# A change to a kernel

A Trainium2 kernel in Tile for eight cores. Each change is traced through the code before it is run; then its result is given, and at the end why.

## The inputs

From the reference program:

~~~python
kernel_name = 'mk_seq_postln_d1_jaxref_r8_6734e9'
~~~

The reference program's inputs, by name, type and shape, before any split over the cores:

~~~text
L0_attn_x: bfloat16 [8, 256, 128]
L0_attn_Wq: bfloat16 [128, 128]
L0_attn_bq: bfloat16 [128]
L0_attn_Wk: bfloat16 [128, 8]
L0_attn_bk: bfloat16 [8]
L0_attn_Wv: bfloat16 [128, 8]
L0_attn_bv: bfloat16 [8]
L0_attn_Wo: bfloat16 [128, 128]
L0_attn_bo: bfloat16 [128]
L0_ffn_g1: bfloat16 [128]
L0_ffn_g2: bfloat16 [128]
L0_ffn_wq: bfloat16 [128, 1024]
L0_ffn_wk: bfloat16 [128, 256]
L0_ffn_wv: bfloat16 [128, 256]
L0_ffn_wo: bfloat16 [1024, 128]
L0_ffn_router_w: bfloat16 [128, 8]
L0_ffn_router_b: bfloat16 [8]
L0_ffn_w1: bfloat16 [8, 128, 256]
L0_ffn_w2: bfloat16 [8, 128, 256]
L0_ffn_w3: bfloat16 [8, 256, 128]
~~~

## The kernel

This version passes the check below. Parts that the changes do not touch are left out, as marked.

~~~python
import numpy as np
import concourse.bass as bass
import concourse.tile as tile
from concourse import mybir
F32 = mybir.dt.float32
F32R = mybir.dt.float32r
BF = mybir.dt.bfloat16
U32 = mybir.dt.uint32
ALU = mybir.AluOpType
ACTF = mybir.ActivationFunctionType
AX = mybir.AxisListType
def input_shard_spec():
    return {"L0_attn_x": (("core_a", "core_b", "hbm"), None, None)}
def _tables():
    t = np.arange(256, dtype=np.float32)
    fr = (1.0 / 10000.0 ** (np.arange(0, 8, 2, dtype=np.float32) / np.float32(8))).astype(np.float32)
    ang = (t[:, None] * fr[None, :]).astype(np.float32)
    s1, c1 = np.sin(ang), np.cos(ang)
    C1 = np.concatenate([c1, -c1], 1).reshape(2, 128, 8).transpose(1, 0, 2).reshape(128, 16)
    S1 = np.concatenate([s1, s1], 1).reshape(2, 128, 8).transpose(1, 0, 2).reshape(128, 16)
    th = (10000.0 ** (-np.arange(0, 64, 2, dtype=np.float32) / 64)).astype(np.float32)
    tk = np.outer(t, th).astype(np.float32)
# ... lines 23 to 25 left out
    iota = np.tile(np.arange(8, dtype=np.float32)[None], (128, 1))
    return np.ascontiguousarray(np.concatenate([C1, S1, iota], 1).astype(np.float32)), np.ascontiguousarray(
        np.concatenate([C2, S2], 1).astype(np.float32)
    )
def kernel(tc, ins, outs):
    nc = tc.nc
    out = outs[0]
    A = {k[8:]: v for k, v in ins.items() if k.startswith("L0_attn_")}
# ... lines 34 to 39 left out
    PE, ACT, DVE, POOL = mybir.EngineType.PE, mybir.EngineType.Activation, mybir.EngineType.DVE, mybir.EngineType.Pool
    NV = 128
    with ExitStack() as es:
        cp = es.enter_context(tc.sbuf_pool(name="const", bufs=1))
        wk_ = es.enter_context(tc.sbuf_pool(name="work", bufs=1))
        ppool = es.enter_context(tc.sbuf_pool(name="pp", bufs=4))
        psS = es.enter_context(tc.psum_pool(name="psS", bufs=2))
        psm = es.enter_context(tc.psum_pool(name="psm", bufs=1))
        tiles = {}
        def T(shape, dt, name):
            if name not in tiles:
                tiles[name] = wk_.tile(shape, dt, name=name)
            return tiles[name]
        def bank(i, shape, dt=F32, name="sm"):
            return psm.tile(shape, dt, tag="b%d" % i, name="%s_b%d" % (name, i))
        es.enter_context(tc.manual_schedule(engines={PE, ACT, DVE, POOL}))
        warmt = cp.tile([128, 512], BF, name="warmt")
        nc.vector.memset(warmt[:], 0.0)
        wps = bank(3, [128, 512], name="warm")
        def warm(n, cols=512):
            for _ in range(n):
                nc.tensor.matmul(wps[:, 0:cols], lhsT=warmt[:, 0:128], rhs=warmt[:, 0:cols], start=True, stop=True)
        x_sb = cp.tile([128, 2, 128], BF, name="x_sb")
        nc.sync.dma_start(out=x_sb[:], in_=A["x"].rearrange("o (q p) c -> p (o q) c", p=128))
        wall = cp.tile([128, 144], BF, name="wall")
        ball = cp.tile([1, 144], BF, name="ball")
# ... lines 66 to 68 left out
        idf = cp.tile([128, 128], F32, name="idf")
        idb = cp.tile([128, 128], BF, name="idb")
        onesb = cp.tile([128, 128], BF, name="onesb")
        nc.gpsimd.memset(idf[:], 0.0)
        nc.gpsimd.affine_select(out=idb[:], in_=idf[:], pattern=[[-1, 128]], compare_op=ALU.not_equal, fill=1.0, base=0, channel_multiplier=1)
        nc.gpsimd.dma_start(out=ball[:, 0:128], in_=A["bq"][:].unsqueeze(0))
        nc.gpsimd.dma_start(out=ball[:, 128:136], in_=A["bk"][:].unsqueeze(0))
        nc.gpsimd.dma_start(out=ball[:, 136:144], in_=A["bv"][:].unsqueeze(0))
        nc.gpsimd.affine_select(out=idf[:], in_=idf[:], pattern=[[-1, 128]], compare_op=ALU.not_equal, fill=1.0, base=0, channel_multiplier=1)
        nc.vector.memset(onesb[:], 1.0)
        sc_sb = cp.tile([128, 40], F32, name="sc_sb")
# ... lines 80 to 83 left out
        wo1 = cp.tile([128, 128], BF, name="wo1")
        nc.sync.dma_start(out=wo1[:], in_=A["Wo"][:, :])
        bob = cp.tile([128, 128], BF, name="bob")
        nc.sync.dma_start(out=bob[:], in_=A["bo"][:].partition_broadcast(128))
        g1 = cp.tile([128, 1], BF, name="g1")
        nc.sync.dma_start(out=g1[:], in_=Fi["g1"][:].unsqueeze(1))
        wk2 = cp.tile([128, 256], BF, name="wk2")
        nc.sync.dma_start(out=wk2[:], in_=Fi["wk"][:, :])
        wq2 = cp.tile([128, 1024], BF, name="wq2")
        nc.sync.dma_start(out=wq2[:], in_=Fi["wq"][:, :])
        tab2 = cp.tile([128, 2, 256], F32, name="tab2")
        nc.sync.dma_start(out=tab2[:], in_=ropec_d[:, :].rearrange("p (a t) -> p a t", a=2))
        wv2 = cp.tile([128, 256], BF, name="wv2")
        nc.sync.dma_start(out=wv2[:], in_=Fi["wv"][:, :])
        wo2 = cp.tile([128, 8, 128], BF, name="wo2")
        nc.sync.dma_start(out=wo2[:], in_=Fi["wo"].rearrange("(k p) d -> p k d", p=128))
        g2 = cp.tile([128, 1], BF, name="g2")
        nc.sync.dma_start(out=g2[:], in_=Fi["g2"][:].unsqueeze(1))
        g2b16 = cp.tile([128, 128], BF, name="g2b16")
        g2b = cp.tile([128, 128], F32, name="g2b")
        nc.sync.dma_start(out=g2b16[:], in_=Fi["g2"][:].partition_broadcast(128))
        rw_b = cp.tile([128, 8], BF, name="rw_b")
        nc.sync.dma_start(out=rw_b[:], in_=Fi["router_w"][:, :])
        rbb = cp.tile([128, 8], BF, name="rbb")
        nc.sync.dma_start(out=rbb[:], in_=Fi["router_b"][:].partition_broadcast(128))
        pid = nc.sync.partition_id()
        rmask = cp.tile([1, 8], F32, name="rmask_sb")
        nc.sync.dma_start(out=rmask[:], in_=rmask_d[bass.ds(pid, 1), :])
        rmb = cp.tile([1, 8, 128], BF, name="rmb")
        w1 = cp.tile([128, 8, 256], BF, name="w1")
        nc.sync.dma_start(out=w1[:], in_=Fi["w1"].rearrange("e d h -> d e h"))
        w2 = cp.tile([128, 8, 256], BF, name="w2")
        nc.sync.dma_start(out=w2[:], in_=Fi["w2"].rearrange("e d h -> d e h"))
        w3 = cp.tile([128, 8, 2, 128], BF, name="w3")
        nc.sync.dma_start(out=w3[:], in_=Fi["w3"].rearrange("e (c p) d -> p e c d", p=128))
        utri = cp.tile([128, 128], BF, name="utri")
        ustr = cp.tile([128, 128], BF, name="ustr")
        nc.gpsimd.affine_select(out=utri[:], in_=onesb[:], pattern=[[1, 128]], compare_op=ALU.is_ge, fill=0.0, base=0, channel_multiplier=-1)
        nc.gpsimd.affine_select(out=ustr[:], in_=onesb[:], pattern=[[1, 128]], compare_op=ALU.is_gt, fill=0.0, base=0, channel_multiplier=-1)
        vst = wk_.tile([128, 2, NV], F32R, name="vst")
        vf = wk_.tile([128, 2, 8], F32, name="vf")
# ... lines 125 to 127 left out
        xT = wk_.tile([128, 2, 128], BF, name="xT")
# ... lines 129 to 132 left out
        R = wk_.tile([128, 2, 17, 8], F32, name="R")
        Rb = wk_.tile([128, 2, 17, 8], F32, name="Rb")
        pq = bank(1, [128, 2, 144])
        for q in range(2):
            nc.tensor.matmul(pq[:, q, :], lhsT=xT[:, q, :], rhs=wall[:], start=True, stop=False)
            nc.tensor.matmul(pq[:, q, :], lhsT=onesb[0:1, :], rhs=ball[:], start=False, stop=True)
        warm(4)
        qk = pq[:, :, 0:136].rearrange("p q (h d) -> p q h d", d=8)
# ... lines 141 to 145 left out
        Q32 = wk_.tile([128, 2, 16, 4, 8], BF, name="Q32")
        K32 = wk_.tile([128, 2, 4, 4, 8], BF, name="K32")
# ... lines 148 to 152 left out
        nc.vector.tensor_copy(kv[:, :, :, 0, :], rk)
        nc.vector.tensor_tensor(out=kv[:, :, :, 1, :], in0=rk, in1=kv[:, :, :, 0, :], op=ALU.subtract)
        QT = wk_.tile([128, 4, 2, 128], BF, name="QT")
        KT = wk_.tile([128, 2, 128], BF, name="KT")
# ... lines 157 to 159 left out
        for q in range(2):
            nc.vector.tensor_tensor(out=Q32[:, q, :, 2:4, :], in0=rq[q], in1=Q32[:, q, :, 0:2, :], op=ALU.subtract)
        nc.scalar.copy(KT[:], pk[:])
        nc.vector.tensor_copy(vst[:, :, 0:8], vf[:])
        nc.vector.tensor_tensor(out=vst[:, :, 8:16], in0=vf[:], in1=vst[:, :, 0:8].bitcast(F32), op=ALU.subtract)
        pqts = [bank(1, [128, 2, 2, 128], BF, name="pqt"), bank(2, [128, 2, 2, 128], BF, name="pqt")]
        for j in range(4):
            for q in range(2):
                nc.tensor.transpose(pqts[j // 2][:, j % 2, q, :], Q32[:, q, 4 * j : 4 * j + 4].rearrange("p h a d -> p (h a d)"), idb[:])
        nc.vector.tensor_copy(QT[:, 0:1], pqts[0][:, 0:1])
        nc.scalar.copy(QT[:, 1:2], pqts[0][:, 1:2])
        nc.vector.tensor_copy(QT[:, 2:3], pqts[1][:, 0:1])
        nc.vector.tensor_copy(QT[:, 3:4], pqts[1][:, 1:2])
        wq2s = cp.tile([128, 1024], BF, name="wq2s")
        wk2s = cp.tile([128, 256], BF, name="wk2s")
        g1f = cp.tile([128, 1], F32, name="g1f")
        g2f = cp.tile([128, 1], F32, name="g2f")
        xb = wk_.tile([128, 2, 128], F32, name="xb")
        onesf = cp.tile([1, 128], F32, name="onesf")
        mhalf = cp.tile([128, 2, 1], F32, name="mhalf")
        v2h = wk_.tile([128, 2, 4, 66], F32R, name="v2h")
        nc.vector.memset(v2h[:, :, :, 64:66].bitcast(F32), 1.0)
        nc.vector.memset(mhalf[:], -0.5)
        nc.vector.memset(onesf[:], 1.0)
        def swap_copy(eng, dst, src, h, d):
            dv = dst.rearrange("p (h a d) -> p h a d", a=2, d=d)
            sv = src.rearrange("p (h a d) -> p h a d", a=2, d=d)
            eng.tensor_copy(dv[:, :, 0, :], sv[:, :, 1, :])
            eng.tensor_copy(dv[:, :, 1, :], sv[:, :, 0, :])
        R128 = float(np.sqrt(128.0))
        h2 = wk_.tile([128, 2, 129], F32, name="h2")
        nc.vector.memset(h2[:, :, 128:129], float(np.sqrt(128.0 * 1e-6)))
        iota1 = wk_.tile([128, 8], F32, name="iota1")
        ebase = cp.tile([128, 2, 1], F32, name="ebase")
        nc.vector.memset(ebase[:], float(np.e))
        one2 = cp.tile([128, 2, 1], F32, name="one2")
        mone2 = cp.tile([128, 2, 1], F32, name="mone2")
        o1 = wk_.tile([128, 2, 16, 8], F32, name="o1")
        o1w = wk_.tile([128, 2, 16, 16], F32, name="o1w")
        po = [bank(2, [128, 512]), bank(0, [128, 512])]
        def score_chunk(ps, lhs, rhs):
            for kb, lo, hi in ((0, 0, 256), (1, 256, 384)):
                for i in range(2):
                    nc.tensor.matmul(ps[:, i, lo:hi], lhsT=lhs(i, kb), rhs=rhs(i, kb), start=True, stop=True)
        def exp_mask(ps, scale):
            P = ppool.tile([128, 2, 384], F32R, name="P", tag="P")
            nc.scalar.activation(P[:], ps[:, :, 0:384], ACTF.Exp, scale=scale)
            for b in (0, 256):
                pv = P[:, :, b : b + 128]
                nc.gpsimd.affine_select(out=pv, in_=pv.bitcast(F32), pattern=[[0, 2], [1, 128]], compare_op=ALU.is_ge, fill=0.0, base=0, channel_multiplier=-1)
            return P
        Ps = {}
        for s in range(8 + 3):
            if s >= 3:
                P = Ps.pop(s - 3)
                for i in range(2):
                    h = 2 * (s - 3) + i
                    o_ = slice(18 * h, 18 * h + NV)
                    nc.tensor.matmul(po[0][:, o_], lhsT=P[:, i, 0:128], rhs=vst[:, 0, :], start=True, stop=True)
                    nc.tensor.matmul(po[1][:, o_], lhsT=P[:, i, 128:256], rhs=vst[:, 0, :], start=True, stop=False)
                    nc.tensor.matmul(po[1][:, o_], lhsT=P[:, i, 256:384], rhs=vst[:, 1, :], start=False, stop=True)
            if s < 8:
                ps = psS.tile([128, 2, 512], F32, tag="S", name="S")
                def lhs(i, kb, s=s):
                    r = 32 * ((2 * s + i) % 4)
                    return KT[r : r + 32, kb, :]
                def rhs(i, kb, s=s):
                    h = 2 * s + i
                    r = 32 * (h % 4)
                    return QT[r : r + 32, h // 4, kb:2, :].rearrange("p q t -> p (q t)")
                score_chunk(ps, lhs, rhs)
                Ps[s] = exp_mask(ps, float(1.0 / np.sqrt(8.0)))
            if s == 1:
                warm(4)
# ... lines 234 to 245 left out
        rec1 = wk_.tile([128, 2, 16, 1], F32, name="rec1")
# ... lines 247 to 251 left out
        for q in range(2):
            nc.vector.tensor_tensor(out=o1[:, q], in0=o1w[:, q, :, 0:8], in1=o1w[:, q, :, 8:16], op=ALU.add)
        def rsqrt(dst, src):
            nc.gpsimd.tensor_tensor(out=dst, in0=src, in1=mhalf[:], op=ALU.pow)
        def mid1(fast):
            o1h = T([128, 2, 128], BF, name="o1h")
            o1l = T([128, 2, 128], BF, name="o1l")
# ... lines 259 to 261 left out
            for q in range(2):
                nc.tensor.transpose(pots[q][:], o1[:, q].rearrange("p h d -> p (h d)"), idf[:])
                nc.scalar.copy(o1h[:, q], pots[q][:])
                nc.vector.tensor_tensor(out=o1l[:, q], in0=pots[q][:], in1=o1h[:, q], op=ALU.subtract)
            for q in range(2):
                nc.tensor.matmul(pas[:, q, :], lhsT=o1h[:, q, :], rhs=wo1[:], start=True, stop=False)
                nc.tensor.matmul(pas[:, q, :], lhsT=o1l[:, q, :], rhs=wo1[:], start=False, stop=True)
            if fast:
                warm(6)
# ... lines 271 to 288 left out
            for q in range(2):
                nc.vector.tensor_scalar(out=xn[:, q], in0=h1[:, q], scalar1=mv1[:, q, 0:1], scalar2=ms1[:, q, :], op0=ALU.subtract, op1=ALU.mult)
            pxs = [bank(1, [128, 128]), bank(2, [128, 128])]
            for q in range(2):
                nc.tensor.transpose(pxs[q][:], xn[:, q, :], idf[:])
                nc.scalar.mul(xnh[:, q], pxs[q][:], g1f[:])
                nc.vector.scalar_tensor_tensor(out=xnl[:, q], in0=pxs[q][:], scalar=g1f[:], in1=xnh[:, q], op0=ALU.mult, op1=ALU.subtract)
            if fast:
                warm(2)
            return h1, mv1, rs1, x1, x1p, xnh, xnl
        h1, mv1, rs1, x1, x1p, xnh, xnl = mid1(True)
        xh = xnh[:].rearrange("p q t -> p (q t)")
        xl = xnl[:].rearrange("p q t -> p (q t)")
        v2l = wk_.tile([128, 2, 4, 64], BF, name="v2l")
        v2f = wk_.tile([128, 2, 4, 64], F32, name="v2f")
        pab = [None]
        def proj(wp, wsw, pr=None):
            if pr is None:
                pr = bank(0, [128, 2, 256], name="proj")[:]
            for a, w in enumerate((wp, wsw)):
                nc.tensor.matmul(pr[:, a, :], lhsT=w, rhs=xh, start=True, stop=False)
                nc.tensor.matmul(pr[:, a, :], lhsT=w, rhs=xl, start=False, stop=True)
            return pr
        def rope2(pr, dst, eng=nc.vector):
            ab = ppool.tile([128, 2, 256], F32, name="ab", tag="ab")
            nc.vector.tensor_tensor(out=ab[:], in0=pr, in1=tab2[:], op=ALU.mult)
            eng.tensor_tensor(out=dst, in0=ab[:, 0, :], in1=ab[:, 1, :], op=ALU.add)
        def wcols(w, c):
            return w[:, 128 * c : 128 * c + 128]
        k2T = wk_.tile([128, 2, 256], F32, name="k2T")
        q2T = wk_.tile([128, 8, 256], F32, name="q2T")
        o2 = wk_.tile([128, 2, 16, 64], F32, name="o2")
        rec2 = wk_.tile([128, 2, 16, 1], F32, name="rec2")
        oTh = wk_.tile([128, 8, 256], BF, name="oTh")
        oTl = wk_.tile([128, 8, 256], BF, name="oTl")
        def x1_out():
            for q in range(2):
                nc.gpsimd.tensor_scalar(out=x1[:, q], in0=h1[:, q], scalar1=mv1[:, q, 0:1], scalar2=rs1[:, q, :], op0=ALU.subtract, op1=ALU.mult)
            for q in range(2):
                for b in range(2):
                    nc.sync.dma_start(out=x1p[64 * q : 64 * q + 64, b, :], in_=x1[b::2, q, :])
        k2h = wk_.tile([128, 2, 256], BF, name="k2h")
        k2l = wk_.tile([128, 2, 256], BF, name="k2l")
        q2h = wk_.tile([128, 8, 256], BF, name="q2h")
        q2l = wk_.tile([128, 8, 256], BF, name="q2l")
        fills = [psS.tile([128, 2, 2, 256], F32, tag="S", name="S") for _ in range(2)]
        pk0 = proj(wcols(wk2, 0), wcols(wk2s, 0), fills[0][:, 0])
        pq0 = proj(wcols(wq2, 0), wcols(wq2s, 0), fills[0][:, 1])
        rope2(pk0, k2T[:, 0, :], nc.gpsimd)
        pk1 = proj(wcols(wk2, 1), wcols(wk2s, 1), fills[1][:, 0])
        rope2(pq0, q2T[:, 0, :])
        pq1 = proj(wcols(wq2, 1), wcols(wq2s, 1))
        rope2(pk1, k2T[:, 1, :], nc.gpsimd)
        pv = bank(2, [128, 2, 256])
        for q in range(2):
            nc.tensor.matmul(pv[:, q, :], lhsT=xnh[:, q, :], rhs=wv2[:], start=True, stop=False)
            nc.tensor.matmul(pv[:, q, :], lhsT=xnl[:, q, :], rhs=wv2[:], start=False, stop=True)
        rope2(pq1, q2T[:, 1, :])
        pvv = pv[:].rearrange("p q (h d) -> p q h d", h=4)
        nc.scalar.copy(v2h[:, :, :, 0:64], pvv)
        def pv_2(P, kvs):
            Pb = P[:].bitcast(BF).rearrange("p i (t two) -> p i t two", two=2)
            po2 = bank(1, [128, 2, 2, 66])
            for i in range(2):
                kvh = kvs[i]
                for q, blks in ((0, ((0, 0),)), (1, ((128, 0), (256, 1)))):
                    for n, (b, kb) in enumerate(blks):
                        nc.tensor.matmul(po2[:, q, i, :], lhsT=P[:, i, b : b + 128], rhs=v2h[:, kb, kvh, :], start=(n == 0), stop=False)
                    for n, (b, kb) in enumerate(blks):
                        nc.tensor.matmul(po2[:, q, i, 0:64], lhsT=Pb[:, i, b : b + 128, 1], rhs=v2l[:, kb, kvh, :], start=False, stop=(n == len(blks) - 1))
            return po2
        def scores3(ps, c):
            t = c % 2
            for kb, lo, hi in ((0, 0, 256), (1, 256, 384)):
                for n, (k_, q_) in enumerate(((k2h, q2h), (k2l, q2h), (k2h, q2l))):
                    for i in range(2):
                        r = slice(64 * i, 64 * i + 64)
                        nc.tensor.matmul(ps[:, i, lo:hi], lhsT=k_[r, t, 128 * kb : 128 * kb + 128], rhs=q_[r, c, 128 * kb : 256], start=(n == 0), stop=(n == 2))
        pacc = bank(3, [128, 2, 128], name="pacc")
        onescol = cp.tile([128, 1], F32, name="onescol")
        nc.vector.memset(onescol[:], 1.0)
        sfc = wk_.tile([128, 2, 32], F32, name="sfc")
        sfn = wk_.tile([128, 2], F32, name="sfn")
        def safe_count(n, r):
            rv = r[:].rearrange("p q h o -> p (q h o)")
            nc.vector.tensor_scalar(out=sfc[:, n], in0=rv, scalar1=1e-30, scalar2=None, op0=ALU.is_gt)
            nc.vector.scalar_tensor_tensor(out=sfc[:, n], in0=rv, scalar=1e25, in1=sfc[:, n], op0=ALU.is_lt, op1=ALU.mult, accum_out=sfn[:, n : n + 1])
        for c in range(0, 8 + 3):
            if c < 8:
                ps = psS.tile([128, 2, 512], F32, tag="S", name="S")
                if c < 2:
                    score_chunk(
                        ps,
                        lambda i, kb: k2T[64 * i : 64 * i + 64, c, 128 * kb : 128 * kb + 128],
                        lambda i, kb: q2T[64 * i : 64 * i + 64, c, 128 * kb : 256],
                    )
                else:
                    scores3(ps, c)
                if 2 <= c + 1 < 8:
                    nc.scalar.copy(q2h[:, c + 1], q2T[:, c + 1])
                Ps[c] = exp_mask(ps, 0.125)
            if c == 0:
                nc.scalar.copy(k2h[:], k2T[:])
                nc.vector.tensor_tensor(out=v2l[:], in0=pvv, in1=v2h[:, :, :, 0:64].bitcast(F32), op=ALU.subtract)
            if 2 <= c + 1 < 8:
                nc.vector.tensor_tensor(out=q2l[:, c + 1], in0=q2T[:, c + 1], in1=q2h[:, c + 1], op=ALU.subtract)
            if c + 2 < 8:
                rope2(proj(wcols(wq2, c + 2), wcols(wq2s, c + 2)), q2T[:, c + 2, :], nc.gpsimd)
            if c == 0:
                nc.vector.tensor_tensor(out=k2l[:], in0=k2T[:], in1=k2h[:], op=ALU.subtract)
            if c == 2:
                x1_out()
            d = c - 1
            if 0 <= d < 8:
                P = Ps.pop(d)
                po2 = pv_2(P, [(2 * d + i) % 4 for i in range(2)])
                rec = rec2[:, :, 2 * d : 2 * d + 2, :]
                nc.vector.reciprocal(rec, po2[:, :, :, 64:65])
                if d == 1:
                    safe_count(0, rec1)
                nc.vector.tensor_tensor(out=o2[:, :, 2 * d : 2 * d + 2, :], in0=po2[:, :, :, 0:64], in1=rec.to_broadcast([128, 2, 2, 64]), op=ALU.mult)
            d = c - 2
            if 0 <= d < 8:
                pt2 = bank(0 if d == 7 else 2, [128, 2, 128])
                for q in range(2):
                    nc.tensor.transpose(pt2[:, q, :], o2[:, q, 2 * d : 2 * d + 2, :].rearrange("p h d -> p (h d)"), idf[:])
                pf = pt2[:].rearrange("p q t -> p (q t)")
                nc.scalar.copy(oTh[:, d], pf)
                if d == 7:
                    safe_count(1, rec2)
                nc.vector.tensor_tensor(out=oTl[:, d], in0=pf, in1=oTh[:, d], op=ALU.subtract)
            d = c - 3
            if 0 <= d < 8:
                for j in range(2):
                    for n, src in enumerate((oTh, oTl)):
                        w = src[:, d].rearrange("p (t two) -> p two t", two=2)[:, j, :]
                        nc.tensor.matmul(pacc[:, j, :], lhsT=w, rhs=wo2[:, d, :], start=(d == 0 and j == 0 and n == 0), stop=(d == 7 and n == 1), skip_group_check=True)
            if d == 6:
                pfl = bank(1, [1, 1], name="pfl")
                for n in range(2):
                    nc.tensor.matmul(pfl[:], lhsT=sfn[:, n : n + 1], rhs=onescol[:], start=(n == 0), stop=(n == 1))
                flag = wk_.tile([1, 1], mybir.dt.int32, name="flag")
                nc.vector.tensor_scalar(out=flag[:], in0=pfl[:], scalar1=8192.0, scalar2=None, op0=ALU.is_lt)
        warm2 = [bank(1, [128, 512], name="warm2")]
        def warmb(n):
            for _ in range(n):
                nc.tensor.matmul(warm2[-1][:], lhsT=warmt[:, 0:128], rhs=warmt[:], start=True, stop=True)
        warmb(4)
        def true_max(lhs, rhs, scale):
            ps = psS.tile([128, 2, 512], F32, tag="S", name="S")
            for qb, kb, lo in ((0, 0, 0), (1, 0, 128), (1, 1, 256)):
                for i in range(2):
                    nc.tensor.matmul(ps[:, i, lo : lo + 128], lhsT=rhs(i, qb), rhs=lhs(i, kb), start=True, stop=True)
            X = T([128, 2, 384], F32, name="Xs")
            nc.scalar.copy(X[:], ps[:, :, 0:384])
            for b in (0, 256):
                xv = X[:, :, b : b + 128]
                nc.gpsimd.affine_select(out=xv, in_=xv, pattern=[[0, 2], [-1, 128]], compare_op=ALU.is_ge, fill=-3e38, base=0, channel_multiplier=1)
            nm = T([128, 2, 2], F32, name="nm")
            rng = (slice(0, 128), slice(128, 384))
            for qb in range(2):
                nc.vector.reduce_max(nm[:, :, qb : qb + 1], X[:, :, rng[qb]], axis=AX.X)
            nc.vector.tensor_scalar(out=nm[:], in0=nm[:], scalar1=-scale, scalar2=None, op0=ALU.mult)
            for i in range(2):
                for qb in range(2):
                    nc.scalar.activation(X[:, i, rng[qb]], X[:, i, rng[qb]], ACTF.Exp, scale=scale, bias=nm[:, i, qb : qb + 1])
            pt_ = psS.tile([128, 2, 512], F32, tag="S", name="S")
            for i in range(2):
                for b in (0, 128, 256):
                    nc.tensor.transpose(pt_[:, i, b : b + 128], X[:, i, b : b + 128], idf[:])
            P = ppool.tile([128, 2, 384], F32R, name="P", tag="P")
            nc.vector.tensor_copy(P[:], pt_[:, :, 0:384])
            return P
        def slow_attention():
            po_s = T([128, 2, 2, 18], F32, name="po_s")
            QTj = T([128, 2, 128], BF, name="QTj")
            with tc.For_i(0, 4, 1) as j:
                nc.vector.tensor_copy(QTj[:], QT[:, bass.ds(j, 1)].rearrange("p o q t -> p (o q) t"))
                for u in range(2):
                    P = true_max(
                        lambda i, kb: KT[32 * (2 * u + i) : 32 * (2 * u + i) + 32, kb, :],
                        lambda i, qb: QTj[32 * (2 * u + i) : 32 * (2 * u + i) + 32, qb, :],
                        float(1.0 / np.sqrt(8.0)),
                    )
                    pp_ = bank(2 * u, [128, 2, 2, 18], name="pp_")
                    for i in range(2):
                        nc.tensor.matmul(pp_[:, 0, i, :], lhsT=P[:, i, 0:128], rhs=vst[:, 0, 0:18], start=True, stop=True)
                        nc.tensor.matmul(pp_[:, 1, i, :], lhsT=P[:, i, 128:256], rhs=vst[:, 0, 0:18], start=True, stop=False)
                        nc.tensor.matmul(pp_[:, 1, i, :], lhsT=P[:, i, 256:384], rhs=vst[:, 1, 0:18], start=False, stop=True)
                    nc.vector.tensor_copy(po_s[:], pp_[:])
                    rc = T([128, 2, 2, 1], F32, name="rc_s")
                    nc.vector.reciprocal(rc[:], po_s[:, :, :, 16:17])
                    nc.vector.tensor_tensor(out=po_s[:, :, :, 0:8], in0=po_s[:, :, :, 0:8], in1=po_s[:, :, :, 8:16], op=ALU.add)
                    for i in range(2):
                        nc.vector.tensor_tensor(out=o1[:, :, bass.ds(j * 4 + (2 * u + i), 1), :].rearrange("p q o d -> p q (o d)"), in0=po_s[:, :, i, 0:8], in1=rc[:, :, i, :].to_broadcast([128, 2, 8]), op=ALU.mult)
            mid1(False)
            for u in range(2):
                rope2(proj(wcols(wk2, u), wcols(wk2s, u)), k2T[:, u, :])
            pv = bank(2, [128, 2, 256], name="pv_s")
            for q in range(2):
                nc.tensor.matmul(pv[:, q, :], lhsT=xnh[:, q, :], rhs=wv2[:], start=True, stop=False)
                nc.tensor.matmul(pv[:, q, :], lhsT=xnl[:, q, :], rhs=wv2[:], start=False, stop=True)
            pvv = pv[:].rearrange("p q (h d) -> p q h d", h=4)
            nc.scalar.copy(v2h[:, :, :, 0:64], pvv)
            nc.vector.tensor_tensor(out=v2l[:], in0=pvv, in1=v2h[:, :, :, 0:64].bitcast(F32), op=ALU.subtract)
            x1_out()
            hacc = T([128, 2, 128], F32, name="hacc")
            nc.vector.memset(hacc[:], 0.0)
            qt = T([128, 256], F32, name="qt_s")
            oc = T([128, 2, 2, 64], F32, name="oc_s")
            och = T([128, 256], BF, name="och_s")
            ocl = T([128, 256], BF, name="ocl_s")
            with tc.For_i(0, 4, 1) as j:
                for u in range(2):
                    w0 = bass.ds(j * 256 + 128 * u, 128)
                    rope2(proj(wq2[:, w0], wq2s[:, w0]), qt[:])
                    P = true_max(
                        lambda i, kb: k2T[64 * i : 64 * i + 64, u, 128 * kb : 128 * kb + 128],
                        lambda i, qb: qt[64 * i : 64 * i + 64, 128 * qb : 128 * qb + 128],
                        0.125,
                    )
                    po2 = pv_2(P, [(2 * u + i) % 4 for i in range(2)])
                    rc = T([128, 2, 2, 1], F32, name="rc_s")
                    nc.vector.reciprocal(rc[:], po2[:, :, :, 64:65])
                    nc.vector.tensor_tensor(out=oc[:], in0=po2[:, :, :, 0:64], in1=rc[:].to_broadcast([128, 2, 2, 64]), op=ALU.mult)
                    pt2 = bank(2, [128, 2, 128], name="pt2_s")
                    for q in range(2):
                        nc.tensor.transpose(pt2[:, q, :], oc[:, q].rearrange("p h d -> p (h d)"), idf[:])
                    pf = pt2[:].rearrange("p q t -> p (q t)")
                    nc.scalar.copy(och[:], pf)
                    nc.vector.tensor_tensor(out=ocl[:], in0=pf, in1=och[:], op=ALU.subtract)
                    pa = bank(0, [128, 2, 128], name="pa_s")
                    for jj in range(2):
                        for n, src in enumerate((och, ocl)):
                            w = src[:].rearrange("p (t two) -> p two t", two=2)[:, jj, :]
                            nc.tensor.matmul(pa[:, jj, :], lhsT=w, rhs=wo2[:, bass.ds(j * 2 + u, 1), :].rearrange("p o d -> p (o d)"), start=(n == 0), stop=(n == 1))
                    nc.vector.tensor_tensor(out=hacc[:], in0=hacc[:], in1=pa[:], op=ALU.add)
# ... lines 526 to 531 left out
        gdum = wk_.tile([1, 1], BF, name="gdum")
# ... lines 533 to 537 left out
        hTh = wk_.tile([128, 2, 128], BF, name="hTh")
        hTl = wk_.tile([128, 2, 128], BF, name="hTl")
        nc.scalar.mul(hTh[:], phs[:], g2f[:])
        sq = wk_.tile([128, 2, 129], F32, name="sq")
        ms2 = wk_.tile([128, 2, 1], F32, name="ms2")
        for q in range(2):
            nc.vector.scalar_tensor_tensor(out=sq[:, q], in0=h2[:, q], scalar=1.0, in1=h2[:, q], op0=ALU.mult, op1=ALU.mult, accum_out=ms2[:, q])
        rsqrt(ms2[:], ms2[:])
        nc.vector.scalar_tensor_tensor(out=hTl[:], in0=phs[:], scalar=g2f[:], in1=hTh[:], op0=ALU.mult, op1=ALU.subtract)
        pl = bank(2, [128, 2, 8], name="pl")
        for q in range(2):
            nc.tensor.matmul(pl[:, q, :], lhsT=hTh[:, q, :], rhs=rw_b[:], start=True, stop=False)
            nc.tensor.matmul(pl[:, q, :], lhsT=hTl[:, q, :], rhs=rw_b[:], start=False, stop=True)
        lg = wk_.tile([128, 2, 8], F32, name="lg")
        xf = wk_.tile([128, 2, 128], F32, name="xf")
        xfc = wk_.tile([128, 2, 128], BF, name="xfc")
        acc = wk_.tile([128, 2, 128], F32, name="acc")
        d01 = wk_.tile([128, 2, 1], F32, name="d01")
        e01 = wk_.tile([128, 2, 1], F32, name="e01")
        PT = nc.gpsimd.tensor_tensor
# ... lines 558 to 565 left out
        xfb = wk_.tile([128, 256], BF, name="xfb")
# ... lines 567 to 569 left out
        top = wk_.tile([128, 2, 8], F32, name="top")
        idx = wk_.tile([128, 2, 8], U32, name="idx")
        for q in range(2):
            nc.vector.max(top[:, q, :], lg[:, q, :])
        for q in range(2):
            nc.vector.max_index(idx[:, q, :], top[:, q, :], lg[:, q, :])
        PT(out=d01[:], in0=top[:, :, 1:2], in1=top[:, :, 0:1], op=ALU.subtract)
        PT(out=e01[:], in0=ebase[:], in1=d01[:], op=ALU.pow)
        idxf = wk_.tile([128, 2, 2], F32, name="idxf")
        nc.vector.tensor_copy(idxf[:], idx[:, :, 0:2])
        oh = wk_.tile([128, 2, 2, 8], BF, name="oh")
        iob = iota.unsqueeze(1).unsqueeze(1).to_broadcast([128, 2, 2, 8])
        nc.vector.tensor_tensor(out=oh[:], in0=idxf[:].unsqueeze(3).to_broadcast([128, 2, 2, 8]), in1=iob, op=ALU.is_equal)
        hb = wk_.tile([128, 8, 2, 256], BF, name="hb")
        ysb = wk_.tile([128, 8, 2, 128], BF, name="ysb")
        ubs = {}
        def uw(e):
            if e % 3 == 2:
                pu = [bank(1, [128, 512], name="U")[:], bank(3, [128, 512], name="U")[:]]
            else:
                t = psS.tile([128, 2, 512], F32, tag="S", name="U")
                pu = [t[:, 0, :], t[:, 1, :]]
            for c in range(2):
                for n, w in enumerate((w1, w2)):
                    nc.tensor.matmul(pu[n][:, 256 * c : 256 * c + 256], lhsT=w[:, e, 128 * c : 128 * c + 128], rhs=xfb[:], start=True, stop=True)
            return pu
        def um(e, pu):
            ub = ppool.tile([128, 512], F32, name="ub", tag="ub")
            nc.scalar.copy(ub[:], pu[0])
            nc.vector.tensor_tensor(out=ub[:], in0=ub[:], in1=pu[1], op=ALU.mult)
            ubs[e] = ub
        def gel(e):
            nc.scalar.activation(hb[:, e], ubs.pop(e)[:].rearrange("p (c t) -> p c t", c=2), ACTF.Gelu)
        yps = []
        def ym(e):
            if not yps:
                yps.append(bank(2, [128, 2, 2, 128], name="yp"))
            yp = yps[0][:, e % 2]
            for q in range(2):
                for c in range(2):
                    nc.tensor.matmul(yp[:, q, :], lhsT=hb[:, e, c, 128 * q : 128 * q + 128], rhs=w3[:, e, c, :], start=(c == 0), stop=(c == 1))
            return yp
        ohc = wk_.tile([128, 2, 2, 8], BF, name="ohc")
        nc.vector.tensor_tensor(out=ohc[:, :, 1, :], in0=oh[:, :, 0, :], in1=oh[:, :, 1, :], op=ALU.add)
# ... lines 614 to 616 left out
        pc = bank(2, [128, 16], name="pc")
        nc.tensor.matmul(pc[:], lhsT=onesb[:], rhs=ohf[0], start=True, stop=False)
        nc.tensor.matmul(pc[:], lhsT=onesb[:], rhs=ohf[1], start=False, stop=True)
        cnt = wk_.tile([1, 16], BF, name="cnt")
        nc.vector.tensor_copy(cnt[:], pc[0:1, :])
        pos = bank(0, [128, 2, 16], name="pos")
        skip = dict(skip_group_check=True)
        nc.tensor.matmul(pos[:].rearrange("p q f -> p (q f)"), lhsT=warmt[:, 0:128], rhs=warmt[:, 0:32], start=True, stop=False)
        nc.tensor.matmul(pos[:, 0, :], lhsT=utri[:], rhs=ohf[0], start=False, stop=False, **skip)
        nc.tensor.matmul(pos[:, 0, :], lhsT=ustr[:], rhs=ohf[1], start=False, stop=False, **skip)
        nc.tensor.matmul(pos[:, 1, :], lhsT=utri[:], rhs=ohf[0], start=False, stop=False, **skip)
        nc.tensor.matmul(pos[:, 1, :], lhsT=utri[:], rhs=ohf[1], start=False, stop=False, **skip)
        um(0, u0)
        u1 = uw(1)
        every = wk_.tile([1, 8, 16], BF, name="every")
# ... lines 632 to 634 left out
        NE = 6
        sc = wk_.tile([128, 2, 2], F32, name="sc")
        ohe = wk_.tile([128, 2, 2, 8], F32, name="ohe")
        em = wk_.tile([128, 2, 2, 8], F32, name="em")
        ak = wk_.tile([128, 2, 2], F32, name="ak")
        tm = wk_.tile([128, 2, 2], F32, name="tm")
        mm = wk_.tile([128, 2, 1], F32, name="mm")
        wy = wk_.tile([128, 2, 1], F32, name="wy")
        wx = wk_.tile([128, 2, 1], F32, name="wx")
        xw = wk_.tile([128, 2, 128], F32, name="xw")
        nwx = wk_.tile([128, 2, 1], F32, name="nwx")
        coef = wk_.tile([128, 2, 8], F32, name="coef")
        dg = wk_.tile([128, 2, NE, 128], BF, name="dg")
# ... lines 648 to 658 left out
        yc = None
        def route(n):
            if n == 0:
                for r in range(8):
                    nc.tensor.matmul(pos[:].rearrange("p q f -> p (q f)"), lhsT=rmb[:, r, :], rhs=every[:, r, :].unsqueeze(1).to_broadcast([1, 2, 16]), start=False, stop=(r == 7), **({} if r == 7 else skip))
                nc.vector.scalar_tensor_tensor(out=em[:].rearrange(f4), in0=pos[:].rearrange("p q f -> p (q f)"), scalar=256.0, in1=ohe[:].rearrange(f4), op0=ALU.is_lt, op1=ALU.mult)
            if n == 1:
# ... lines 666 to 680 left out
        for e in range(1, 9):
            if e + 1 < 8:
                um(e + 1, us.pop(e + 1))
            if e == 2:
                route(1)
# ... lines 686 to 706 left out
            if e == 8:
                yc = bank(0, [128, 2, 128], name="yc")
                for x in range(NE):
                    for q in range(2):
                        nc.tensor.matmul(yc[:, q, :], lhsT=dg[:, q, x, :], rhs=ysb[:, x, q, :], start=(x == 0 and q == 0), stop=False, skip_group_check=True)
                for q in range(2):
                    nc.tensor.matmul(yc[:, q, :], lhsT=idb[:], rhs=ysb[:, 6, q, :], start=False, stop=True, skip_group_check=True)
                for q in range(2):
                    nc.vector.scalar_tensor_tensor(out=acc[:, q], in0=yp[:, q, :], scalar=coef[:, q, 7:8], in1=acc[:, q], op0=ALU.mult, op1=ALU.add)
                for q in range(2):
                    nc.vector.tensor_tensor(out=acc[:, q], in0=acc[:, q], in1=yc[:, q], op=ALU.add)
        fin = wk_.tile([128, 2, 128], BF, name="fin")
        st3 = wk_.tile([128, 2, 6], F32, name="st3")
        mv3 = wk_.tile([128, 2, 2], F32, name="mv3")
        rs3 = wk_.tile([128, 2, 1], F32, name="rs3")
# ... lines 722 to 724 left out
        for q in range(2):
            nc.vector.tensor_scalar(out=rs3[:, q], in0=mv3[:, q, 1:2], scalar1=1e-5, scalar2=None, op0=ALU.add)
            nc.gpsimd.tensor_tensor(out=rs3[:, q], in0=rs3[:, q], in1=mhalf[:, q], op=ALU.pow)
        for q in range(2):
            nc.vector.tensor_scalar(out=fin[:, q], in0=acc[:, q], scalar1=mv3[:, q, 0:1], scalar2=rs3[:, q, :], op0=ALU.subtract, op1=ALU.mult)
        full = wk_.tile([128, 8, 256], BF, name="full")
        finv = fin[:].rearrange("p q d -> p (q d)")
        NP = 4
        W = 128 // NP
        parts = [full[W * n : W * n + W] for n in range(NP)]
        outv = out.rearrange("r (p two) d -> p r (two d)", two=2)
        with tc.collective(replica_groups=[list(range(8))], shared_outs=parts, sems=NP) as cc:
            for n in range(NP):
# ... lines 738 to 740 left out
        for n in range(NP):
            (nc.sync if n % 2 == 0 else nc.scalar).dma_start(out=outv[W * n : W * n + W], in_=parts[n])
~~~

## The check

Each version is built for the chip and then run in the instruction-level simulator with its race detector on. The run must end, and the outputs must be finite and agree with the reference within bounds. A version can fail by a data race, a semaphore race, a deadlock, NaN or inf, wrong values, a read of memory that it has not written, or a refusal by the build. The simulator fills memory that was never written with NaN and refuses most reads of bytes that still belong to an earlier tile. Tile gives a tile its slot at its first write; tiles of one tag take their slots in the order in which the code first writes them, while other ready work may be reordered; a deadlock over slots is found when the kernel is built.

## Change 1, to the kernel above

~~~diff
--- before.py
+++ after.py
@@ -177,8 +177,8 @@
         xb = wk_.tile([128, 2, 128], F32, name="xb")
         onesf = cp.tile([1, 128], F32, name="onesf")
         mhalf = cp.tile([128, 2, 1], F32, name="mhalf")
-        v2h = wk_.tile([128, 2, 4, 66], F32R, name="v2h")
-        nc.vector.memset(v2h[:, :, :, 64:66].bitcast(F32), 1.0)
+        v2h = wk_.tile([128, 2, 4, 66], BF, name="v2h")
+        nc.vector.memset(v2h[:, :, :, 64:66], 1.0)
         nc.vector.memset(mhalf[:], -0.5)
         nc.vector.memset(onesf[:], 1.0)
         def swap_copy(eng, dst, src, h, d):
@@ -201,12 +201,12 @@
             for kb, lo, hi in ((0, 0, 256), (1, 256, 384)):
                 for i in range(2):
                     nc.tensor.matmul(ps[:, i, lo:hi], lhsT=lhs(i, kb), rhs=rhs(i, kb), start=True, stop=True)
-        def exp_mask(ps, scale):
-            P = ppool.tile([128, 2, 384], F32R, name="P", tag="P")
+        def exp_mask(ps, scale, dt=F32R):
+            P = ppool.tile([128, 2, 384], dt, name="P", tag="P")
             nc.scalar.activation(P[:], ps[:, :, 0:384], ACTF.Exp, scale=scale)
             for b in (0, 256):
                 pv = P[:, :, b : b + 128]
-                nc.gpsimd.affine_select(out=pv, in_=pv.bitcast(F32), pattern=[[0, 2], [1, 128]], compare_op=ALU.is_ge, fill=0.0, base=0, channel_multiplier=-1)
+                nc.gpsimd.affine_select(out=pv, in_=pv if dt == F32 else pv.bitcast(F32), pattern=[[0, 2], [1, 128]], compare_op=ALU.is_ge, fill=0.0, base=0, channel_multiplier=-1)
             return P
         Ps = {}
         for s in range(8 + 3):
@@ -346,16 +346,23 @@
         rope2(pq1, q2T[:, 1, :])
         pvv = pv[:].rearrange("p q (h d) -> p q h d", h=4)
         nc.scalar.copy(v2h[:, :, :, 0:64], pvv)
-        def pv_2(P, kvs):
-            Pb = P[:].bitcast(BF).rearrange("p i (t two) -> p i t two", two=2)
+        def hi_bits(P):
+            return P[:].bitcast(BF).rearrange("p i (t two) -> p i t two", two=2)[:, :, :, 1]
+        def p_low(P):
+            Pl = ppool.tile([128, 2, 384], BF, name="Pl", tag="Pl")
+            nc.vector.tensor_tensor(out=Pl[:], in0=P[:], in1=hi_bits(P), op=ALU.subtract)
+            return Pl
+        def pv_2(P, Pl, kvs):
+            Ph = hi_bits(P)
             po2 = bank(1, [128, 2, 2, 66])
             for i in range(2):
                 kvh = kvs[i]
                 for q, blks in ((0, ((0, 0),)), (1, ((128, 0), (256, 1)))):
                     for n, (b, kb) in enumerate(blks):
-                        nc.tensor.matmul(po2[:, q, i, :], lhsT=P[:, i, b : b + 128], rhs=v2h[:, kb, kvh, :], start=(n == 0), stop=False)
+                        nc.tensor.matmul(po2[:, q, i, :], lhsT=Ph[:, i, b : b + 128], rhs=v2h[:, kb, kvh, :], start=(n == 0), stop=False)
+                        nc.tensor.matmul(po2[:, q, i, 0:64], lhsT=Ph[:, i, b : b + 128], rhs=v2l[:, kb, kvh, :], start=False, stop=False)
                     for n, (b, kb) in enumerate(blks):
-                        nc.tensor.matmul(po2[:, q, i, 0:64], lhsT=Pb[:, i, b : b + 128, 1], rhs=v2l[:, kb, kvh, :], start=False, stop=(n == len(blks) - 1))
+                        nc.tensor.matmul(po2[:, q, i, :], lhsT=Pl[:, i, b : b + 128], rhs=v2h[:, kb, kvh, :], start=False, stop=(n == len(blks) - 1))
             return po2
         def scores3(ps, c):
             t = c % 2
@@ -373,6 +380,13 @@
             rv = r[:].rearrange("p q h o -> p (q h o)")
             nc.vector.tensor_scalar(out=sfc[:, n], in0=rv, scalar1=1e-30, scalar2=None, op0=ALU.is_gt)
             nc.vector.scalar_tensor_tensor(out=sfc[:, n], in0=rv, scalar=1e25, in1=sfc[:, n], op0=ALU.is_lt, op1=ALU.mult, accum_out=sfn[:, n : n + 1])
+        Pls = {}
+        pfs = {}
+        def low(d):
+            if d in pfs:
+                if d == 7:
+                    safe_count(1, rec2)
+                nc.vector.tensor_tensor(out=oTl[:, d], in0=pfs.pop(d), in1=oTh[:, d], op=ALU.subtract)
         for c in range(0, 8 + 3):
             if c < 8:
                 ps = psS.tile([128, 2, 512], F32, tag="S", name="S")
@@ -386,12 +400,14 @@
                     scores3(ps, c)
                 if 2 <= c + 1 < 8:
                     nc.scalar.copy(q2h[:, c + 1], q2T[:, c + 1])
-                Ps[c] = exp_mask(ps, 0.125)
+                    nc.gpsimd.tensor_tensor(out=q2l[:, c + 1], in0=q2T[:, c + 1], in1=q2h[:, c + 1], op=ALU.subtract)
+                Ps[c] = exp_mask(ps, 0.125, F32)
+            if c - 1 in Ps:
+                Pls[c - 1] = p_low(Ps[c - 1])
+            low(c - 3)
             if c == 0:
                 nc.scalar.copy(k2h[:], k2T[:])
-                nc.vector.tensor_tensor(out=v2l[:], in0=pvv, in1=v2h[:, :, :, 0:64].bitcast(F32), op=ALU.subtract)
-            if 2 <= c + 1 < 8:
-                nc.vector.tensor_tensor(out=q2l[:, c + 1], in0=q2T[:, c + 1], in1=q2h[:, c + 1], op=ALU.subtract)
+                nc.vector.tensor_tensor(out=v2l[:], in0=pvv, in1=v2h[:, :, :, 0:64], op=ALU.subtract)
             if c + 2 < 8:
                 rope2(proj(wcols(wq2, c + 2), wcols(wq2s, c + 2)), q2T[:, c + 2, :], nc.gpsimd)
             if c == 0:
@@ -401,7 +417,7 @@
             d = c - 1
             if 0 <= d < 8:
                 P = Ps.pop(d)
-                po2 = pv_2(P, [(2 * d + i) % 4 for i in range(2)])
+                po2 = pv_2(P, Pls.pop(d), [(2 * d + i) % 4 for i in range(2)])
                 rec = rec2[:, :, 2 * d : 2 * d + 2, :]
                 nc.vector.reciprocal(rec, po2[:, :, :, 64:65])
                 if d == 1:
@@ -414,9 +430,7 @@
                     nc.tensor.transpose(pt2[:, q, :], o2[:, q, 2 * d : 2 * d + 2, :].rearrange("p h d -> p (h d)"), idf[:])
                 pf = pt2[:].rearrange("p q t -> p (q t)")
                 nc.scalar.copy(oTh[:, d], pf)
-                if d == 7:
-                    safe_count(1, rec2)
-                nc.vector.tensor_tensor(out=oTl[:, d], in0=pf, in1=oTh[:, d], op=ALU.subtract)
+                pfs[d] = pf
             d = c - 3
             if 0 <= d < 8:
                 for j in range(2):
@@ -434,7 +448,7 @@
             for _ in range(n):
                 nc.tensor.matmul(warm2[-1][:], lhsT=warmt[:, 0:128], rhs=warmt[:], start=True, stop=True)
         warmb(4)
-        def true_max(lhs, rhs, scale):
+        def true_max(lhs, rhs, scale, dt=F32R):
             ps = psS.tile([128, 2, 512], F32, tag="S", name="S")
             for qb, kb, lo in ((0, 0, 0), (1, 0, 128), (1, 1, 256)):
                 for i in range(2):
@@ -456,7 +470,7 @@
             for i in range(2):
                 for b in (0, 128, 256):
                     nc.tensor.transpose(pt_[:, i, b : b + 128], X[:, i, b : b + 128], idf[:])
-            P = ppool.tile([128, 2, 384], F32R, name="P", tag="P")
+            P = ppool.tile([128, 2, 384], dt, name="P", tag="P")
             nc.vector.tensor_copy(P[:], pt_[:, :, 0:384])
             return P
         def slow_attention():
@@ -490,7 +504,7 @@
                 nc.tensor.matmul(pv[:, q, :], lhsT=xnl[:, q, :], rhs=wv2[:], start=False, stop=True)
             pvv = pv[:].rearrange("p q (h d) -> p q h d", h=4)
             nc.scalar.copy(v2h[:, :, :, 0:64], pvv)
-            nc.vector.tensor_tensor(out=v2l[:], in0=pvv, in1=v2h[:, :, :, 0:64].bitcast(F32), op=ALU.subtract)
+            nc.vector.tensor_tensor(out=v2l[:], in0=pvv, in1=v2h[:, :, :, 0:64], op=ALU.subtract)
             x1_out()
             hacc = T([128, 2, 128], F32, name="hacc")
             nc.vector.memset(hacc[:], 0.0)
@@ -506,8 +520,9 @@
                         lambda i, kb: k2T[64 * i : 64 * i + 64, u, 128 * kb : 128 * kb + 128],
                         lambda i, qb: qt[64 * i : 64 * i + 64, 128 * qb : 128 * qb + 128],
                         0.125,
+                        F32,
                     )
-                    po2 = pv_2(P, [(2 * u + i) % 4 for i in range(2)])
+                    po2 = pv_2(P, p_low(P), [(2 * u + i) % 4 for i in range(2)])
                     rc = T([128, 2, 2, 1], F32, name="rc_s")
                     nc.vector.reciprocal(rc[:], po2[:, :, :, 64:65])
                     nc.vector.tensor_tensor(out=oc[:], in0=po2[:, :, :, 0:64], in1=rc[:].to_broadcast([128, 2, 2, 64]), op=ALU.mult)
~~~

### Trace

1. Inventory, in the diff's order.
   - `v2h` becomes BF, and its memset loses the bitcast.
   - `exp_mask` takes a dtype; tag "P" may now be F32 or F32R, `[128, 2, 384]`.
   - `pv_2` splits P into `hi_bits(P)` and a BF tile `Pl` (new tag "Pl", 4 bufs); all its matmuls on bank 1 become BF.
   - `Pls`, `pfs` and `low(d)` appear; `low` holds `safe_count(1, rec2)` and the `oTl` subtract.
   - In the second attention loop, `q2l` moves to gpsimd, P becomes F32, `p_low` and `low(c - 3)` are called, and `v2l` drops a bitcast.
   - `pv_2` receives `Pls.pop(d)`.
   - The `d = c - 2` block keeps only the `oTh` copy and stores `pfs[d] = pf` (bank 2, or bank 0 for 7).
   - `true_max` takes a dtype, and the slow path passes F32 and `p_low(P)`.

2. Does the smaller `v2h` lose a byte that someone reads? Columns 64:66 get 1.0 by memset. Columns 0:64 are written by `nc.scalar.copy(v2h[:, :, :, 0:64], pvv)`. `v2l` subtracts the rounded BF value, so `v2h + v2l` carries V. These are SBUF destinations, so PSUM's narrow-write rule does not apply. All bytes have a writer before `pv_2`.

3. Is the view in `hi_bits` sound? 384 F32 words become 768 BF elements. Splitting by `two=2` and taking index 1 gives the upper half of each word, shape `[128, 2, 384]`, step 2. The upper half of an fp32 word is its truncation to bf16. `P - Ph` is then the remainder, stored as BF in `Pl`. Both inputs are in SBUF and start at partition 0. The operands agree in shape.

4. Accumulation on bank 1.
   - For q=0 the sequence is `Ph*v2h` (start), `Ph*v2l` on columns 0:64, `Pl*v2h` (stop).
   - For q=1 it is `Ph*v2h` (start), `Ph*v2l`, `Ph*v2h` for block 256, `Ph*v2l`, then two `Pl*v2h`, the last with stop.
   - Could a second start break an open group? Each (i, q) region finishes before the next start, so clearing the bank's bits touches only finished sums, whose data stay; the Trainium skill's PSUM page says that `first_mm` clears bits and not data.
   - Column 64 gets `Ph + Pl`, the full row sum.

5. Slots of "Pl" and "P".
   - At c=0, `c - 1 in Ps` asks for -1. The first loop pops 0 to 7 by s=10, so `Ps` was empty before c=0 and nothing is made.
   - At c=1, `Ps[0]` exists, `Pls[0]` is made and popped in that trip.
   - At c=4, `Pls[3]` is made and popped.
   - At c=8, `Pls[7]` is made and popped. At c=9 there is no `Ps[8]`.
   - One `Pl` lives per trip against four slots, and at most two P. "Pl" adds 4 x 1536 = 6144 bytes per partition, while `v2h` gives back 1056. The printed large tiles leave far more room than that.

6. Is `q2l` on gpsimd fed in time? At c=1 it reads `q2T[:, 2]`, which `rope2(..., nc.gpsimd)` wrote at c=0, and `q2h[:, 2]`, copied by ACT one line above. At c=6 it reads index 7, written at c=5. `scores3` uses index c+1 one trip later. All operands are SBUF, so GpSimd's lack of a PSUM port does not matter.

7. Does the held `pf` outlive its bank?
   - `pfs[0]` is stored at c=2 in bank 2. `low(0)` reads it at c=3, ahead of the next `pt2` in that trip.
   - `pfs[5]` is stored at c=7 and read at c=8.
   - `pfs[7]` is stored at c=9 in bank 0 and read at c=10; no `proj` takes bank 0 after c=5, as `c + 2 < 8` fails.
   - `pv` in bank 2 is last read at c=0. The `pacc` matmuls for d run at c = d+3, after `low(c - 3)` wrote `oTl[:, d]`. The bank handoff makes no cycle.

8. Who writes `sfn` before its first read? `sfn` is `wk_.tile([128, 2], F32)`. In the printed code its only writes are `accum_out=sfn[:, n : n + 1]` inside `safe_count`. Column 0 is written by `safe_count(0, rec1)` at d=1 of the first block, c=2.
   - Column 1 was written under `d = c - 2`, `if d == 7`, so at c=9.
   - It now sits in `low(d)` with `d == 7`, called as `low(c - 3)`, so at c=10.

9. The reader is `if d == 6:` after `d = c - 3`, so it runs at c=9. There `nc.tensor.matmul(pfl[:], lhsT=sfn[:, n : n + 1], rhs=onescol[:], ...)` runs for n=0 and n=1. At c=9, `low(6)` runs the subtract only, because `d == 7` is false there. Does anything else fill column 1 by then? No memset of `sfn` is printed after its allocation, and the `if d == 6` block is not altered. The matmul with n=1 therefore reads `sfn[:, 1:2]` one trip before its first write.

10. Can scheduling repair this? `es.enter_context(tc.manual_schedule(engines={PE, ACT, DVE, POOL}))` names both PE and DVE, and the read stands earlier in the code than the write. A dependency tracked from traced order makes the later write wait for the earlier read, never the reverse. So on every schedule the matmul sees never-written SBUF, filled with NaN.

11. What follows downstream? `pfl` would be NaN, and `flag` is `pfl < 8192.0`. That comparison is likely false, which may select the fast path and leave finite outputs. The branch itself is partly left out. A pass would need the unwritten read and the NaN on the way both to go unnoticed, which the check does not allow.

12. The slow path is briefly clean: `true_max(..., F32)` writes P by DVE, `p_low(P)` reads it, and `v2l` is refreshed before the loop.

13. Weighing: operands, slots, banks and accumulation groups close. One fault remains and is certain: at c=9 the `pfl` matmul reads `sfn[:, 1:2]`, whose only writer moved to c=10. Its first sign should be the read of unwritten memory, with a NaN in `pfl` as its consequence. The forecast is a failure by that read.

Verdict before the run: it reads memory that it has not written, or goes out of bounds (chance of passing: 6 in 100).

### Result

The version read memory that it had not written, or went out of bounds.

~~~text
concourse.bass_interp.WorkerFailure: Worker process crashed during simulation: 1 (exit code 1), 2 (exit code 1), 3 (exit code 1), 4 (exit code 1), 5 (exit code 1), 6 (exit code 1), 7 (exit code 1), 8 (exit code 1)
Worker 1 raised RuntimeError: Attempt to read data for sbuf tensor sfn_509 (id: 96) accessed memory that's uninitialized
(The other workers' errors are in this exception's `raised`, and on stderr.)
~~~

## Trying a fix

Steps 8 and 9 found it: the message's `sfn_509` is `sfn`, and column 1 is read by the `pfl` matmul at c=9 while `safe_count(1, rec2)` waits for c=10. The repair runs the count at c=9, once `rec2` is complete, keeping the subtract deferred.

~~~diff
--- before.py
+++ after.py
@@ -385,6 +385,4 @@
         def low(d):
             if d in pfs:
-                if d == 7:
-                    safe_count(1, rec2)
                 nc.vector.tensor_tensor(out=oTl[:, d], in0=pfs.pop(d), in1=oTh[:, d], op=ALU.subtract)
         for c in range(0, 8 + 3):
@@ -432,4 +430,6 @@
                 nc.scalar.copy(oTh[:, d], pf)
                 pfs[d] = pf
+                if d == 7:
+                    safe_count(1, rec2)
             d = c - 3
             if 0 <= d < 8:
~~~

The last `rec2` slice is written at c=8, and at c=9 the `d = c - 2` block now fills `sfn[:, 1:2]` before the `d = c - 3` block reads it. No tile, bank or semaphore is added. `oTl[:, 7]` is still written at c=10 ahead of its `pacc` matmuls. What the crash may have hidden is the rounding of the BF split or a fault in later code; both seem unlikely. Chance of passing: 90 in 100.

The patched version passed the check.

The run confirms that `sfn[:, 1:2]` is now written before the `pfl` matmul reads it, and that nothing behind the crash fails the check; the patched version was not run on a chip. It cures the fault and adds no order beyond the one the read needs. It gives up only the later place of `safe_count(1, rec2)`; the deferred `oTl` subtract, the split products and the gpsimd `q2l` stay.

## Why change 1 failed

The deciding rule is that Tile tracks dependencies in the code's order, so a DVE write traced after a PE read waits for that read and never supplies it. Before the change the call stood in the `d = c - 2` block, ahead of the reader's block in the same trip.

On a chip (not run) the matmul would take stale SBUF bytes into the count compared with 8192.0, so `flag` would not rest on the second safety count. The harm is real, though it depends on those bytes.

The trace in hindsight. The forecast was right and its cause is the real one; steps 8 and 9 decided it. The counts recompute: 4 x 1536 = 6144 bytes for "Pl", 1056 saved on `v2h`, `pfs[7]` stored at c=9 and read at c=10. Step 11's effect on `flag` and the branch rested partly on left-out lines and was marked so; the failing run stopped at the read, so it shows nothing there. The patched version keeps the split products, the delayed `oTl` subtract and the gpsimd `q2l` and passes, which supports steps 3 to 7 in the simulator for the path that the run took.

To carry over. When a call is moved into a helper that runs a trip later in a software-pipelined loop, list every result it writes, accumulator outputs included, and compare its new place, the trip and the position within the trip, with that of each reader.
